# A change to a kernel

A Trainium2 kernel in raw Bass. Each change is traced through the code before it is run; then its result is given, and at the end why.

## The inputs

From the reference program:

~~~python
kernel_name = 'mk_xattn_ffn_d2_seqx_r4_407cd9'
~~~

The reference program's inputs, by name, type and shape:

~~~text
x: float32 [2, 1024, 256]
ctx_1024: float32 [2, 77, 256]
L0_xattn_w_q: float32 [256, 256]
L0_xattn_w_kv: float32 [256, 32]
L0_xattn_w_concat: float32 [256, 256]
L0_ffn_router_w: float32 [8, 256]
L0_ffn_gate_w: float32 [8, 1024, 256]
L0_ffn_up_w: float32 [8, 1024, 256]
L0_ffn_down_w: float32 [8, 256, 1024]
L1_xattn_Wq: float32 [256, 256]
L1_xattn_bq: float32 [256]
L1_xattn_Wk: float32 [256, 256]
L1_xattn_bk: float32 [256]
L1_xattn_Wv: float32 [256, 256]
L1_xattn_bv: float32 [256]
L1_ffn_gate_w: float32 [8, 256]
L1_ffn_w1: float32 [8, 256, 256]
L1_ffn_w2: float32 [8, 256, 256]
L1_ffn_w3: float32 [8, 256, 256]
L1_ffn_w1s: float32 [1, 256, 256]
L1_ffn_w2s: float32 [1, 256, 256]
L1_ffn_w3s: float32 [1, 256, 256]
~~~

## The kernel

This version passes the check below. Parts that the changes do not touch are left out, as marked.

~~~python
import numpy as np
import concourse.bass as bass
from concourse import mybir
from contextlib import ExitStack
P = 128
D = 256
KC = D // P
BATCH, SEQ, NKEY = 2, 1024, 77
NT = BATCH * SEQ // P
GT = 4
NG = NT // GT
GW = GT * P
HEADS, DH = 16, 16
HG = 3
HU = 6
# ... lines 16 to 19 left out
NW = -(-UW // P)
# ... lines 21 to 27 left out
SG = FIRST[HG]
# ... lines 29 to 31 left out
FT = 256
ST = (NT * P * 2 + E * (FT - 1)) // FT
SH = ST * 2
ROWS = NT * P
SPAN = (2, 2, 1, 2, 2, 1, 2, 1) * 3
T0 = len(SPAN)
PAIRS, SINGLES = SPAN.count(2), SPAN.count(1)
BLOCKS = 2 * PAIRS + SINGLES
assert BLOCKS == (NT * P * 2 + E * (P - 1)) // P and SINGLES > E
SLOT = [SPAN[:t].count(2) if SPAN[t] == 2 else PAIRS + SPAN[:t].count(1) for t in range(T0)]
COL = [2 * s if s < PAIRS else PAIRS + s for s in SLOT]
COLS = BLOCKS + BLOCKS % 2
RING = 4
XRING = 8
TL = 4
AHEAD = 8
TOP = 2
YROWS = TOP * NT * P + ST * FT
F0, F1 = 1024, 256
G0 = F0 // (2 * P)
WB = 1024
NB0 = 6
EPS = 1e-5
class Count:
    def __init__(self, sem):
        self.sem, self.base, self.n, self.start = sem, 0, 0, 0
# ... lines 58 to 64 left out
        self.per, self.base, self.n = per, (i - first) * per + self.start, 0
    def leave(self, trips):
        assert self.n == self.per, (self.n, self.per)
        self.base, self.n = self.start + trips * self.per, 0
def build_program(nc, A):
# ... lines 70 to 72 left out
    ctx = ExitStack()
    with ctx:
# ... lines 75 to 87 stand in the diff
        iota_q = sb("iota_q", [P, P, TL], bf16)
        lane1 = sb("lane1", [P, 1])
        turn_q = sb("turn_q", [P, TOP, NT], bf16)
        rank_e = sb("rank_e", [P, NT, E])
        step_b = sb("step_b", [P, 2, E, E])
# ... lines 93 to 98 stand in the diff
        upperb = sb("upperb", [P, P], bf16)
        nege = sb("nege", [HU, UW])
# ... lines 101 to 113 left out
        vp32 = sb("vp32", [NKEY, BATCH, D])
        x_all = sb("x_all", [P, NT, D])
        lg = sb("lg", [P, NT, E])
        mhalf = sb("mhalf", [P, GT])
# ... lines 118 to 126 left out
            d.update({k: sem(f"n{n}_{k}") for k in ("var", "rstd", "xn", "mm", "hi", "lo")})
# ... lines 128 to 130 left out
        t1_32 = sb("t1_32", [P, 2, KC, GW], f32, keyed_rows)
        keyed_rows.close()
        na = norm_set("a", x_a, sb("t_hi_a", [P, KC, GW], f32r), sb("t_lo_a", [P, KC, GW], f32r))
        nb = norm_set("b", xnb[:, 0:GT, :], None, None)
        st1 = {k: sb(f"st1_{k}", [P, 2, GT, 6]) for k in "ab"}
        mv1 = {k: sb(f"mv1_{k}", [P, NG, GT, 2]) for k in "ab"}
        rs1 = {k: sb(f"rs1_{k}", [P, NG, GT]) for k in "ab"}
        nm1 = sb("nm1", [P, NG, GT])
# ... lines 139 to 163 left out
        fnd = sb("fnd", [P, COLS])
        eid_f = sb("eid_f", [P, T0])
        eid = [sb(f"eid{n}", [1, T0], i32) for n in range(2)]
        unused = sb("unused", [P, COLS])
        gat = [sb(f"gat{n}", [P, SH], i32) for n in range(2)]
        sca = [sb(f"sca{n}", [P, SH], i32) for n in range(2)]
# ... lines 170 to 172 left out
        mw_t = sb("mw_t", [P, T0])
# ... lines 174 to 210 left out
        xr = sb("xr", [P, 2, 2, D])
# ... lines 212 to 214 left out
        h_hi, h_lo = sb("h_hi", [P, G0, 2, FT], f32r), sb("h_lo", [P, G0, 2, FT], f32r)
        ye = sb("ye", [P, 2, 2, D])
        wr = sb("wr", [P, NB0, WB])
        t1 = ExitStack()
        pt1 = sb("pt1", [NKEY, 2, GT, P], f32, t1)
# ... lines 220 to 227 left out
        w_hi, w_lo = sb("w_hi", [P, NB0, WB], f32r), sb("w_lo", [P, NB0, WB], f32r)
# ... lines 229 to 231 left out
        tb_lo = [na["t_hi"], na["t_lo"]]
        def shared_part(h, g):
            at = slice(0, 2) if g == NG - 1 else slice(2, 4)
            return h[:, at, :, :].rearrange("p q j n -> p q (j n)")
# ... lines 236 to 250 stand in the diff
            return wr[:, TOP * (g - 2) + c, :].rearrange("p (t d) -> p t d", d=D)
        ps = ctx.enter_context(nc.psum_tensor("ps", [P, 8, 512], f32))
        x_first, x_in, c_in, w_in0, wc_in, l1_in, ws_in = sem("x_first"), sem("x_in"), sem("c_in"), sem("w_in0"), sem("wc_in"), sem("l1_in"), sem("ws_in")
        ident_ok, const_ok = sem("ident_ok"), sem("const_ok")
        pool_ch, dve_ch = sem("pool_ch"), sem("dve_ch")
        wk_ok, ctx_ok, kv_mm, kv_raw, kv_hi, kv_lo = (sem(n) for n in (
            "wk_ok", "ctx_ok", "kv_mm", "kv_raw", "kv_hi", "kv_lo"))
        ws0_hi, ws0_lo = sem("ws0_hi"), sem("ws0_lo")
# ... lines 259 to 262 left out
        dn_ok, dt_mm, rc_ok, wd_ok, bc_mm, rb_ok, a_ok, a_hs, a_ls = (sem(n) for n in ("dn_ok", "dt_mm", "rc_ok", "wd_ok", "bc_mm", "rb_ok", "a_ok", "a_hs", "a_ls"))
        cc_mm, x1_ok, xn_st, ht_mm = (sem(n) for n in ("cc_mm", "x1_ok", "xn_st", "ht_mm"))
        lg_mm, lg_ok = sem("lg_mm"), sem("lg_ok")
        rw_mm, rw_ok, nm0_ok, raw_mm, t32_ok = sem("rw_mm"), sem("rw_ok"), sem("nm0_ok"), sem("raw_mm"), sem("t32_ok")
        r0 = {k: sem(f"r_{k}") for k in ("sub", "exp", "msk", "mm", "hot", "inv", "eid", "tab", "top")}
        r1 = dict(r0)
        FIRST_ROUTE = dict(sub=2, exp=2, msk=2, mm=1, hot=2, inv=1, eid=1, tab=2, top=0)
        def at(r, k):
# ... lines 271 to 277 stand in the diff
            "sgu_mm", "ss_ok", "shf_ok", "sh_hi", "sh_lo", "sd_mm", "so_ok", "so_st"))
        def ffn_sems(n):
            d = {k: sem(f"f{n}_{k}") for k in ("w_hi", "w_lo", "xt_mm", "xt_hi", "xt_lo", "gu_mm",
                                               "silu", "h_mul", "h_hi", "h_lo", "d_mm", "y_ok")}
            if n == 0:
                d.update({k: [sem(f"f{n}_{k}{p}") for p in range(2)] for k in ("x_in", "y_st")})
            return d
        f0, f1 = ffn_sems(0), ffn_sems(1)
# ... lines 286 to 289 left out
        nm_ok = sem("nm_ok")
        passed = sem("passed")
        block = ctx.enter_context(nc.Block())
        def mm(out, w, x, start, stop):
            return nc.tensor.matmul(out, w, x, start=start, stop=stop, skip_group_check=True)
# ... lines 295 to 324 left out
        def group(t, g):
            return t[:, ds(g * GT, GT), :]
        def rows(t, g):
            return t[ds(g * GW, GW), :].rearrange("(t p) d -> p t d", p=P)
# ... lines 329 to 386 left out
        def parted(t, b):
            return turns_w.index((t, b)) + 1
        def halves(t, half=None):
            return sum(SPAN[:t]) + (SPAN[t] if half is None else half + 1)
        def parts_of(t, k):
            return sum((2, G0)[SPAN[i] - 1] for i in range(t)) + k + 1
# ... lines 393 to 398 left out
        def moved(t):
            return 16 * sum(SPAN[k] for k in range(t % 2, t + 1, 2))
# ... lines 401 to 403 left out
        def _(sp):
# ... lines 405 to 410 left out
            sp.dma_start(wraw[:, :, :], A["wq"]).then_inc(w_in0, 16)
            for g in range(1, NG):
                load_x(g)
            sp.dma_start(wraw2[:, :, :], A["wc"]).then_inc(wc_in, 16)
            sp.dma_start(rw[:, :, :, :], A["rw"]).then_inc(wc_in, 16)
            for dst, name in ((w1k, "w1k"), (w1qT, "w1qT"), (w1v, "w1v")):
                sp.dma_start(dst[:, :, :], A[name]).then_inc(l1_in, 16)
# ... lines 418 to 430 stand in the diff
                    sp.wait_ge(f0["w_lo"], parted(t - 1, b))
                sp.dma_start(wr[:, b, :], A["w0"][ds(e * (NB0 * P) + b * P, P), :]).then_inc(w_in[b], 16)
            expert = {}
            for t, b in turns_w:
                if t not in expert:
                    expert[t] = sp.value_load(eid[0][0:1, SLOT[t]:SLOT[t] + 1], min_val=0, max_val=E - 1)
                load0(t, b, expert[t])
# ... lines 438 to 455 stand in the diff
                    if t >= 2:
                        sp.wait_ge(lo, t - 1)
                    sp.dma_start(wr[:, 2 * (t % 2) + b, 0:n], A[name][ds(e * P, P), :]).then_inc(w_in[2 * (t % 2) + b], 16)
            def store_scaled(g, c):
                last = g == NG - 1
                sp.wait_ge(x3n_ok if last else xs_ok, 2 + c if last else TOP * g + c + 1)
                sp.dma_start(rows(xm_d, c * NG + g), xnb[:, g * GT:(g + 1) * GT, :] if c else once[g][:, :, :]).then_inc(xn_st, 16)
# ... lines 463 to 474 left out
            sp.wait_ge(wd_lo, T0)
            for t in range(T0 - RING, T0):
                sp.wait_ge(y1_st[t % RING], ring_sum(t, RING))
            for g in range(NG):
                load_y(y1_d, g, landed_late)
# ... lines 480 to 486 stand in the diff
            g = nc.gpsimd
            ch = Count(pool_ch)
            def link(ins):
                ins.then_inc(ch.sem, 1)
                pool.wait_ge(ch.sem, ch.up())
            def root(n, k):
                pool.wait_ge(n["var"], k + 1)
                alone(pool)
                rs = n["rs"][:, k % 2, :]
                link(g.tensor_scalar(rs, n["mv"][:, :, 1], EPS, None, ALU.add))
                g.tensor_tensor(rs, rs, mhalf[:, :], ALU.pow).then_inc(n["rstd"], 1)
# ... lines 498 to 504 stand in the diff
                            pattern=[[-1, HU], [0, NKEY]], channel_multiplier=1).then_inc(const_ok, 1)
            link(g.memset(bd[:, :], 1.0))
            link(g.affine_select(out=bd[:, :], in_=bd[:, :], compare_op=ALU.is_ge, fill=0.0, base=0,
                                 pattern=[[-DH, HU], [0, NKEY]], channel_multiplier=1))
            g.affine_select(out=bd[:, :], in_=bd[:, :], compare_op=ALU.is_ge, fill=0.0, base=DH - 1,
                            pattern=[[DH, HU], [0, NKEY]], channel_multiplier=-1).then_inc(const_ok, 1)
# ... lines 511 to 517 left out
            link(g.affine_select(out=rowm[:, :, :], in_=rowm[:, :, :], compare_op=ALU.is_ge, fill=0.0, base=0,
                                 pattern=[[P, NW], [-NKEY, HU]], channel_multiplier=1))
            g.affine_select(out=rowm[:, :, :], in_=rowm[:, :, :], compare_op=ALU.is_ge, fill=0.0, base=NKEY - 1,
                            pattern=[[-P, NW], [NKEY, HU]], channel_multiplier=-1).then_inc(const_ok, 1)
# ... lines 522 to 529 left out
            link(g.affine_select(out=upper[:, :], in_=ones[:, :], compare_op=ALU.is_gt, fill=0.0, base=0,
                                 pattern=[[1, P]], channel_multiplier=-1))
# ... lines 532 to 534 left out
            io = dict(allow_small_or_imprecise_dtypes=True)
# ... lines 536 to 543 left out
            g.iota(tile_b[:, 1, PAIRS:T0, :], pattern=[[-1, SINGLES], [0, E - 1]], base=SINGLES - 1, channel_multiplier=0, **io)
            g.iota(tile_b[:, 0, 0:PAIRS, :], pattern=[[2, PAIRS], [0, E - 1]], base=0, channel_multiplier=0, **io)
            link(g.iota(tile_b[:, 0, PAIRS:T0, :], pattern=[[1, SINGLES], [0, E - 1]], base=2 * PAIRS, channel_multiplier=0, **io))
# ... lines 547 to 553 stand in the diff
                if u >= 2:
                    pool.wait_ge(bc_mm, u - 1)
                g.tensor_copy(wide[:, u % 2, :, 0:h * DH].rearrange("p j (h d) -> p j h d", d=DH),
                              rec[:, u % 2, :, 0:h].rearrange("p j (h o) -> p j h o", o=1).to_broadcast([P, GT, h, DH])
                              ).then_inc(wd_ok, 1)
            def outputs_lo(k, c):
                pool.wait_ge(a_hs, KC * k + c + 1)
                g.tensor_tensor(a_lo[:, k % 2, c, :], a32[:, c, :], a_hi[:, k % 2, c, :], ALU.subtract).then_inc(a_ls, 1)
# ... lines 562 to 567 left out
            for b in range(SG * (NG + 2)):
                gr, st = divmod(b, SG)
# ... lines 570 to 590 left out
            def gather(t, src, f, col, n, span):
                for half in range(span):
                    alone(pool)
                    pool.indirect_dma_start(xr[:, t % 2, half, :], None, src,
                                            bass.IndirectOffsetOnAxis(ap=gat[n][:, col + half:col + half + 1], axis=0)
                                            ).then_inc(f["x_in"][t % 2], 16)
            def scatter(t, dst, f, col, n, span):
# ... lines 598 to 604 stand in the diff
            gather(1, xn_d, f0, COL[1], 0, SPAN[1])
            pool.wait_ge(r0["tab"], 2)
            for t in range(T0):
                if t + 2 < T0:
# ... lines 609 to 630 stand in the diff
                    ins = g.tensor_tensor(ws_lo[:, w, :, :], ws32[w], ws_hi[:, w, :, :], ALU.subtract)
                ins.then_inc(ws0_lo, 1)
            def last_rows():
                q, mv, rs = NG - 1, mv1["b"], rs1["b"]
                pool.wait_ge(nb["rstd"], 2 * NG)
# ... lines 636 to 640 left out
                pool.wait_ge(r1["top"], at(r1, "top") + 2)
                for c in range(TOP):
                    if c:
                        pool.wait_ge(nb["mm"], KC * NG)
                    for j in range(GT):
# ... lines 646 to 665 stand in the diff
            def gather1(t):
                if t >= XRING:
                    pool.wait_ge(f1["xt_mm"], t - XRING + 1)
# ... lines 669 to 687 left out
        def _(act):
            s = nc.scalar
            def copy(o, i):
                return s.activation(o, i, ACT.Copy)
# ... lines 692 to 739 left out
            def exponents(r, k):
                act.wait_ge(r["sub"], at(r, "sub") + k + 1)
                ts = chosen(r, k)
# ... lines 743 to 807 left out
            for j in range(GT):
                t = (NG - 1) * GT + j
                ins = s.activation(nb["x"][:, j, :], x_all[:, t, :], ACT.Identity, bias=nm1[:, 0, j:j + 1],
                                   scale=nb["rs"][:, (NG - 1) % 2, j:j + 1])
# ... lines 812 to 821 left out
            def y0(t):
# ... lines 823 to 826 left out
                for half in range(SPAN[t]):
                    act.wait_ge(f0["d_mm"], halves(t, half))
                    s.activation(ye[:, t % 2, half, :], ps[:, 4 + half, 0:D], ACT.Copy,
                                 scale=mw_t[:, SLOT[t]:SLOT[t] + 1]).then_inc(f0["y_ok"], 1)
# ... lines 831 to 875 left out
            def turned_h_hi(t, k):
                act.wait_ge(ht_mm, 2 * SPAN[:t].count(1) + k + 1)
                copy(h_hi[:, k, :, :].rearrange("p c n -> p (c n)"), ps[:, (5, 6 + t % 2)[k], :]).then_inc(f0["h_hi"], 1)
            for b in range(NB0):
                w0_hi(0, b)
            x_hi0(0)
# ... lines 882 to 892 stand in the diff
                act.wait_ge(ws_in, 48)
                for w in range(3):
                    ins = copy(ws_hi[:, w, :, :], ws32[w])
                ins.then_inc(ws0_hi, 1)
            def keyed(g):
                if g >= 2:
# ... lines 899 to 905 stand in the diff
                    act.wait_ge(p1_mm, g - 1)
                    act.wait_ge(x3_ok, GT * (g - 1))
# ... lines 908 to 922 left out
            def normed_rows(g):
                act.wait_ge(nm_ok, g + 1)
                for j in range(GT):
                    ins = s.activation(xnb[:, g * GT + j, :], x_all[:, g * GT + j, :], ACT.Identity, bias=nm1[:, g, j:j + 1],
                                       scale=rs1["b"][:, g, j:j + 1])
                ins.then_inc(nb["xn"], 1)
# ... lines 929 to 952 left out
            def scaled(g, c):
                act.wait_ge(r1["top"], at(r1, "top") + g // 2 + 1)
                if c:
                    act.wait_ge(nb["mm"], KC * (g + 1))
                else:
                    act.wait_ge(nb["xn"], NG + g + 1)
                for j in range(GT):
                    t = g * GT + j
# ... lines 961 to 994 stand in the diff
            def w1_hi(t, b):
                p, n = t % 2, (WB, WB // 2)[b]
                act.wait_ge(w_in[2 * p + b], 16 * (T0 + t // 2 + 1))
                copy(w_hi[:, 2 * p + b, 0:n], wr[:, 2 * p + b, 0:n]).then_inc((f1["w_hi"], wd_hi)[b], 1)
# ... lines 999 to 1049 left out
        def _(dve):
            v = nc.vector
            ch = Count(dve_ch)
            def link(ins):
                ins.then_inc(ch.sem, 1)
                dve.wait_ge(ch.sem, ch.up())
            def sub(o, a, b):
                return v.tensor_tensor(o, a, b, ALU.subtract)
# ... lines 1058 to 1150 left out
            def exceed(r, k):
                ts = chosen(r, k)
                link(v.tensor_reduce(mx[:, ts], lg[:, ts, :], AX.X, ALU.max))
                sub(pr[:, ts, :], lg[:, ts, :], b_tile(mx[:, ts])).then_inc(r["sub"], 1)
            def choose_first(r, k):
                ts = chosen(r, k)
                dve.wait_ge(r["sub"], at(r, "sub") + k + 1)
                link(v.scalar_tensor_tensor(key[:, ts, :], pr[:, ts, :], 0.0, rank_e[:, ts, :], ALU.is_equal, ALU.mult))
                link(v.tensor_reduce(mx[:, ts], key[:, ts, :], AX.X, ALU.max))
                link(v.tensor_tensor(oh[:, 0, ts, :], key[:, ts, :], b_tile(mx[:, ts]), ALU.is_equal))
            def choose_second(r, k):
                ts = chosen(r, k)
# ... lines 1163 to 1170 left out
            def scores_of(r, k):
                ts = chosen(r, k)
                link(v.tensor_reduce(top[:, 0, ts], ex[:, ts, :], AX.X, ALU.add))
                link(v.reciprocal(top[:, 0, ts], top[:, 0, ts]))
                v.tensor_tensor(top[:, 1, ts], top[:, 1, ts], top[:, 0, ts], ALU.mult).then_inc(r["top"], 1)
# ... lines 1176 to 1185 left out
                                b_tile(nb["rs"][:, g % 2, :]), ALU.mult).then_inc(lg_ok, 1)
# ... lines 1187 to 1215 left out
            for b in range(SG * (NG + 2)):
# ... lines 1217 to 1274 left out
                    choose_second(r0, 0)
                if b == 7:
# ... lines 1277 to 1283 stand in the diff
                        v.tensor_scalar(w1qT[:, e, :], w1qT[:, e, :], wq_mean[:, e:e + 1], D ** -0.5, ALU.subtract, ALU.mult)
                        v.tensor_copy(bq_rep[:, e, :], bq[:, e:e + 1].to_broadcast([P, P]))
# ... lines 1286 to 1293 left out
            def place(n, r):
# ... lines 1295 to 1333 left out
                for c in range(2):
                    v.tensor_scalar(oha[:, c, 0, :, :, :], oh_a[:, c, :, :, :], lane1[:, 0:1], None, ALU.mult)
                    v.tensor_tensor(oha[:, c, 1, :, :, :], oh_a[:, c, :, :, :], turned_row(turn_q[:, c, :], COLS), ALU.mult)
                    v.tensor_tensor(ohb[:, c, :, :, :], places(P), turned_row(sb_f[:, c, :], P), ALU.is_equal).then_inc(r["hot"], 1)
            def tables(n, r):
                found = ps[:, (2, 6)[n], 256:256 + 2 * COLS].rearrange("p (k q) -> p k q", k=2)
                dve.wait_ge(r["inv"], at(r, "inv") + 1)
# ... lines 1341 to 1348 stand in the diff
                link(v.reciprocal(wts[:, 0, :], mx[:, :]))
                link(v.tensor_tensor(wts[:, 1, :], top[:, 1, :], wts[:, 0, :], ALU.mult))
# ... lines 1351 to 1353 left out
                v.tensor_reduce(wsum[:, :], key[:, :, :].rearrange("p t e -> p e t"), AX.X, ALU.add).then_inc(ws_ok, 1)
# ... lines 1355 to 1384 left out
            def pair0(t):
                after = t > 0 and SPAN[t - 1] == 1
                for q in range(G0):
# ... lines 1388 to 1400 left out
                    sub(h_lo[:, q, :, :].rearrange("p c n -> p (c n)"), hf[:, q % 2, :],
                        h_hi[:, q, :, :].rearrange("p c n -> p (c n)")).then_inc(f0["h_lo"], 1)
# ... lines 1403 to 1406 left out
                w0_lo(t + 1, 3)
                x_lo0(t + 1)
# ... lines 1409 to 1423 stand in the diff
                for q in range(G0):
                    dve.wait_ge(f0["silu"], G0 * t + q + 1)
# ... lines 1426 to 1431 left out
                        if on:
                            w0_lo(t + 1, 0)
# ... lines 1434 to 1440 stand in the diff
            for b in range(2, NB0):
                w0_lo(0, b)
                if b == NB0 - 2:
                    x_lo0(0)
# ... lines 1445 to 1471 stand in the diff
                for j in range(GT):
                    ins = v.bn_stats(st1[k][:, q, j, :], x_all[:, g * GT + j, :])
# ... lines 1474 to 1485 stand in the diff
                dve.wait_ge(na["rstd"], NG + g + 1)
                if g >= 2:
                    dve.wait_ge(p1_mm, g - 1)
                    dve.wait_ge(l_exp, GT * (g - 1))
                for j in range(GT):
                    ins = v.scalar_tensor_tensor(p1[:, q, j, 0:NKEY], ps[:, 3 * q + 2, j * KP:j * KP + NKEY], rs1["a"][:, g, j:j + 1],
                                                 c0_b[:, batch_of(g), :], ALU.mult, ALU.add)
                link(ins)
                v.tensor_reduce(m1[:, q, :], p1[:, q, :, 0:NKEY], AX.X, ALU.max, negate=True).then_inc(l_max, 1)
            def residual1(g):
                dve.wait_ge(l_exp, GT * (g + 1))
                link(v.reciprocal(den1[:, g % 2, :], den1[:, g % 2, :]))
# ... lines 1498 to 1504 stand in the diff
                    dve.wait_ge(nb["hi"], KC * g + c + 1)
                    sub(tb_lo[g - 2][:, c, :], ps[:, banks_turned(g) + c, :], tb_hi[:, g - 2, c, :]).then_inc(nb["lo"], 1)
            def keep_logits1(g):
                dve.wait_ge(lg_mm, NG + g + 1)
                dve.wait_ge(nb["rstd"], NG + g + 1)
                v.tensor_tensor(group(lg, g), ps[:, 7, 0:P].rearrange("p (t e) -> p t e", t=GT)[:, :, 0:E],
                                b_tile(rs1["b"][:, g, :]), ALU.mult).then_inc(lg_ok, 1)
# ... lines 1512 to 1517 left out
            def shared_lo(g):
                for i in range(KC):
                    dve.wait_ge(sh_hi, KC * g + i + 1)
                    sub(shared_part(h_lo, g)[:, i, :], hfs[:, i, :], shared_part(h_hi, g)[:, i, :]).then_inc(sh_lo, 1)
            def add_shared(g, halves_=range(2)):
                for h in halves_:
# ... lines 1524 to 1566 stand in the diff
                p, n = t % 2, (WB, WB // 2)[b]
                dve.wait_ge((f1["w_hi"], wd_hi)[b], t + 1)
                sub(w_lo[:, 2 * p + b, 0:n], wr[:, 2 * p + b, 0:n], w_hi[:, 2 * p + b, 0:n]
                    ).then_inc((f1["w_lo"], wd_lo)[b], 1)
# ... lines 1571 to 1614 left out
            dve.wait_ge(sgu_mm, KC * 2)
# ... lines 1616 to 1622 stand in the diff
            gated(2)
# ... lines 1624 to 1635 left out
        def _(pe):
            T = nc.tensor
# ... lines 1638 to 1650 left out
            def block_rows(b):
# ... lines 1652 to 1656 left out
                                 c == 0, c == KC - 1)
# ... lines 1658 to 1664 stand in the diff
                                 c == 0, c == KC - 1)
# ... lines 1666 to 1752 left out
            def scores(b):
                u = UNIT[b]
                j = b - FIRST[u]
                w, bt = width(u, j), batch_of(u // HG)
# ... lines 1757 to 1765 left out
            def values(b):
                u = UNIT[b]
                j = b - FIRST[u]
                w, bt = width(u, j), batch_of(u // HG)
# ... lines 1770 to 1990 left out
            pe.wait_ge(c0_ok, 1)
# ... lines 1992 to 2019 stand in the diff
                                 c == 0, c == KC - 1)
                ins.then_inc(st_mm, 1)
            def turn_weights(g):
                pe.wait_ge(l_exp, GT * (g + 1))
                for j in range(GT):
                    ins = T.transpose(ps[0:NKEY, 3 * (g % 2) + 2, j * P:(j + 1) * P], p1[:, g % 2, j, 0:NKEY], ident[:, :])
                ins.then_inc(p1_mm, 1)
# ... lines 2027 to 2041 stand in the diff
                    ins.then_inc(raw_mm, 1)
            def turn_normed1(g):
                if g == NG - 1:
                    pe.wait_ge(x3n_ok, 1)
                else:
# ... lines 2047 to 2054 stand in the diff
                    ins.then_inc(nb["mm"], 1)
            def shared(g, i, parts=range(2)):
                if g == 0 and i == 0:
                    pe.wait_ge(nb["hi"], KC * 2)
                elif g == 1 and i == 0:
                    pe.wait_ge(nb["lo"], KC * 2)
# ... lines 2061 to 2092 left out
                ins.then_inc(sd_mm, 1)
            idle_products1(6)
# ... lines 2095 to 2128 stand in the diff
            count(r1, 6, 0)
            count(r1, 6, 1)
            turn_normed1(2)
            turn_normed1(3)
            pe.wait_ge(r1["eid"], at(r1, "eid") + 1)
# ... lines 2134 to 2256 left out
~~~

## The check

Each version is built for the chip and then run in the instruction-level simulator with its race detector on. The run must end, and the outputs must be finite and agree with the reference within bounds. A version can fail by a data race, a semaphore race, a deadlock, NaN or inf, wrong values, a read of memory that it has not written, or a refusal by the build. The simulator fills memory that was never written with NaN and refuses most reads of bytes that still belong to an earlier tile.

## Change 1, to the kernel above

~~~diff
--- before.py
+++ after.py
@@ -75,13 +75,12 @@
         sem = lambda name: ctx.enter_context(nc.semaphore(name))
         xn_d = nc.dram_tensor("xn_d", [TOP * NT * P, D], f32).ap()
         xm_d = nc.dram_tensor("xm_d", [TOP * NT * P, D], f32).ap()
-        y0_d = nc.dram_tensor("y0_d", [YROWS, D], f32).ap()
+        x1_d = nc.dram_tensor("x1_d", [(NT + 2) * P, D], f32).ap()
         y1_d = nc.dram_tensor("y1_d", [YROWS, D], f32).ap()
         out_d = A["out"]
         def sb(name, shape, dt=f32, stack=ctx):
             return stack.enter_context(nc.sbuf_tensor(name, shape, dt))
         ident = sb("ident", [P, P])
-        zrow = sb("zrow", [P, D])
         tok0 = sb("tok0", [P, NT])
         tok_of = sb("tok_of", [P, NT])
         tk = sb("tk", [P, 1])
@@ -93,6 +92,8 @@
         tile_b = sb("tile_b", [P, 2, T0, E - 1])
         keep_b = sb("keep_b", [P, 2, E])
         pad1 = sb("pad1", [P, COLS])
+        pad2 = sb("pad2", [P, COLS])
+        again = sb("again", [P, COLS])
         ones = sb("ones", [P, P])
         upper = sb("upper", [P, P])
         onesb = sb("onesb", [P, P], bf16)
@@ -236,15 +237,11 @@
         sgs, hfs = (wr[:, b, :].rearrange("p (c n) -> p c n", c=KC) for b in (4, 5))
         once = [na["x"][:, :, :]] + [b[:, :, :, :].rearrange("p a b n -> p (a b) n") for b in (ye, xr)]
         once += [sg[:, :, :].rearrange("p a (b n) -> p (a b) n", n=D)]
-        def landed_last(g, c):
-            if g < NG - 1:
-                return wr[:, TOP * g + c, :].rearrange("p (t d) -> p t d", d=D)
-            return xr[:, :, :, :].rearrange("p a b d -> p (a b) d") if c else na["x"][:, :, :]
         last_p = (T0 - 1) % 2
-        at_last = w_lo[:, 0:2, :].rearrange("p b (t q) -> p (b t) q", q=P)
+        at_last = w_lo[:, 0, :].rearrange("p (t q) -> p t q", q=P)
         y_hi, y_lo = xe_hi[:, last_p, 0, :], xe_lo[:, last_p, 0, :]
-        def bank_last(g):
-            return 3 if g == 1 else 6
+        def bank_last(g, h):
+            return ((6, 7), (2, 5))[g][h]
         def landed_late(g, c):
             if g < 2:
                 return xnb[:, (TOP * g + c) * GT:(TOP * g + c + 1) * GT, :]
@@ -271,7 +268,7 @@
             return FIRST_ROUTE[k] if r is r1 else 0
         ws_ok, ws_mm, mw_ok = sem("ws_ok"), sem("ws_mm"), sem("mw_ok")
         lt_mm, lt_cp, st_mm, x2d_ok = sem("lt_mm"), sem("lt_cp"), sem("st_mm"), sem("x2d_ok")
-        yl_in, x2_ok, x5_ok = [sem(f"yl_in{b}") for b in range(NG)], sem("x2_ok"), sem("x5_ok")
+        yl_in, x5_ok = [sem(f"yl_in{b}") for b in range(NG)], sem("x5_ok")
         l_max, l_exp, p1_mm, p1_ok, o1_mm, x3_ok, t1_ok, x3n_ok = (sem(n) for n in (
             "l_max", "l_exp", "p1_mm", "p1_ok", "o1_mm", "x3_ok", "t1_ok", "x3n_ok"))
         sgu_mm, ss_ok, shf_ok, sh_hi, sh_lo, sd_mm, so_ok, so_st = (sem(n) for n in (
@@ -418,13 +415,11 @@
             sp.dma_start(bk[:, :], A["bk"]).then_inc(l1_in, 16)
             sp.dma_start(bq[:, :], A["bq"]).then_inc(l1_in, 16)
             sp.dma_start(bv[:, :], A["bv"]).then_inc(l1_in, 16)
-            sp.wait_ge(ident_ok, 1)
-            sp.dma_start(y0_d[0:TOP * NT * P, :].rearrange("(a p) d -> p a d", p=P),
-                         zrow[:, :].rearrange("p (o d) -> p o d", o=1).to_broadcast([P, TOP * NT, D])).then_inc(l1_in, 16)
             with sp.Fori(0, NG) as g:
                 sp.wait_ge(nb["xn"], g + 1)
                 sp.dma_start(rows(xn_d, g), nb["x"][:, :, :]).then_inc(xn_st, 16)
                 sp.dma_start(rows(xn_d, g + NG), nb["x"][:, :, :]).then_inc(xn_st, 16)
+                sp.dma_start(rows(x1_d, g), group(x_all, g)).then_inc(so_st, 16)
             sp.wait_ge(r0["eid"], 1)
             def load0(t, b, e):
                 if t:
@@ -438,18 +433,18 @@
             def load_y(y_d, g, landing):
                 for c in range(TOP):
                     sp.dma_start(landing(g, c), rows(y_d, c * NG + g)).then_inc(yl_in[g], 16)
+            def load_sums(g):
+                sp.dma_start(x_all[:, g * GT:(g + 1) * GT, :], rows(x1_d, g)).then_inc(yl_in[g], 16)
             for t in (T0 - 2, T0 - 3):
                 sp.wait_ge(f0["y_st"][t % 2], moved(t))
-            sp.wait_ge(f0["w_lo"], parted(T0 - 1, G0 - 1))
             for g in range(2):
-                load_y(y0_d, g, landed_last)
-            sp.wait_ge(f0["w_lo"], parted(T0 - 1, NB0 - 1))
-            sp.wait_ge(f0["xt_mm"], T0)
-            for g in range(2, NG):
-                load_y(y0_d, g, landed_last)
+                load_sums(g)
             sp.wait_ge(f0["gu_mm"], G0 * T0)
             for w in range(3):
                 sp.dma_start(ws32[w], A["ws"][:, w, :, :]).then_inc(ws_in, 16)
+            sp.wait_ge(f0["y_st"][(T0 - 1) % 2], moved(T0 - 1))
+            for g in range(2, NG):
+                load_sums(g)
             def load1(t):
                 e = sp.value_load(eid[1][0:1, SLOT[t]:SLOT[t] + 1], min_val=0, max_val=E - 1)
                 for b, (name, n, lo) in enumerate((("w1gu", WB, f1["w_lo"]), ("w1d", WB // 2, wd_lo))):
@@ -480,7 +475,7 @@
             for g in range(NG):
                 sp.wait_ge(x5_ok, g + 1)
                 sp.dma_start(rows(out_d, g), group(x_all, g)).then_inc(so_st, 16)
-            for s, v in ((so_st, 16 * NG), (xn_st, 64 * NG)):
+            for s, v in ((so_st, 32 * NG), (xn_st, 64 * NG)):
                 sp.wait_ge(s, v)
         @block.gpsimd
         def _(pool):
@@ -498,7 +493,6 @@
             link(g.memset(ones[:, :], 1.0))
             g.affine_select(out=ident[:, :], in_=ones[:, :], compare_op=ALU.is_equal, fill=0.0, base=0,
                             pattern=[[1, P]], channel_multiplier=-1)
-            g.memset(zrow[:, :], 0.0)
             g.memset(mhalf[:, :], -0.5).then_inc(ident_ok, 1)
             link(g.memset(nege[:, :], -1.0))
             g.affine_select(out=nege[:, :], in_=nege[:, :], compare_op=ALU.is_equal, fill=0.0, base=0,
@@ -547,7 +541,8 @@
             g.tensor_scalar(tile_b[:, 0, :, :], tile_b[:, 0, :, :], 0.5, None, ALU.mult)
             g.iota(iota_m[:, :, :], pattern=[[0, T0], [1, E]], base=E - 1, channel_multiplier=0, **io)
             g.iota(tok0[:, :], pattern=[[P, NT]], base=1, channel_multiplier=0, **io)
-            g.iota(pad1[:, :], pattern=[[P, COLS]], base=TOP * NT * P + 1, channel_multiplier=1, **io).then_inc(const_ok, 1)
+            g.iota(pad1[:, :], pattern=[[P, COLS]], base=TOP * NT * P + 1, channel_multiplier=1, **io)
+            g.iota(pad2[:, :], pattern=[[0, COLS // 2], [P, 2]], base=NT * P + 1, channel_multiplier=1, **io).then_inc(const_ok, 1)
             def widen(u):
                 h = HEADS_OF[u]
                 pool.wait_ge(rc_ok, u + 1)
@@ -598,7 +593,7 @@
                 for half in range(span):
                     alone(pool)
                     pool.indirect_dma_start(dst, bass.IndirectOffsetOnAxis(ap=sca[n][:, col + half:col + half + 1], axis=0),
-                                            ye[:, t % 2, half, :], None).then_inc(f["y_st"][t % 2], 16)
+                                            ye[:, t % 2, half, :], None, compute_op=ALU.add).then_inc(f["y_st"][t % 2], 16)
             pool.wait_ge(r0["tab"], 1)
             pool.wait_ge(xn_st, 32 * NG)
             gather(0, xn_d, f0, COL[0], 0, SPAN[0])
@@ -609,22 +604,24 @@
                     pool.wait_ge(f0["xt_mm"], t + 1)
                     pool.wait_ge(f0["x_in"][t % 2], moved(t))
                     gather(t + 2, xn_d, f0, COL[t + 2], 0, SPAN[t + 2])
+                if t:
+                    pool.wait_ge(f0["y_st"][(t - 1) % 2], moved(t - 1))
+                else:
+                    pool.wait_ge(so_st, 16 * NG)
                 if t == T0 - 1:
-                    continue
+                    for k in range(2):
+                        pool.wait_ge(yl_in[k], 16)
                 pool.wait_ge(f0["y_ok"], halves(t))
-                if t >= 2:
-                    pool.wait_ge(f0["y_st"][t % 2], moved(t - 2))
-                scatter(t, y0_d, f0, COL[t], 0, SPAN[t])
-            def sum_experts(g):
-                pool.wait_ge(yl_in[g], 32)
-                link(nc.gpsimd.tensor_tensor(landed_last(g, 0), landed_last(g, 0), landed_last(g, 1), ALU.add))
-            def add_experts(g):
-                pool.wait_ge(x2d_ok, g + 1)
-                x2g = x_all[:, g * GT:(g + 1) * GT, :]
-                nc.gpsimd.tensor_tensor(x2g, x2g, landed_last(g, 0), ALU.add).then_inc(x2_ok, 1)
+                scatter(t, x1_d, f0, COL[t], 0, SPAN[t])
             def root_of(n, k, gr):
                 pool.wait_ge(n["var"], NG + gr + 1)
-                g.tensor_tensor(rs1[k][:, gr, :], rs1[k][:, gr, :], mhalf[:, :], ALU.pow).then_inc(n["rstd"], 1)
+                rs = rs1[k][:, gr, :]
+                link(g.tensor_scalar(rs, mv1[k][:, gr, :, 1], EPS, None, ALU.add))
+                g.tensor_tensor(rs, rs, mhalf[:, :], ALU.pow).then_inc(n["rstd"], 1)
+            def shift_of(gr):
+                pool.wait_ge(nb["rstd"], NG + gr + 1)
+                link(g.tensor_tensor(nm1[:, gr, :], mv1["b"][:, gr, :, 0], rs1["b"][:, gr, :], ALU.mult))
+                g.tensor_scalar(nm1[:, gr, :], nm1[:, gr, :], -1.0, None, ALU.mult).then_inc(nm_ok, 1)
             def shared_parts():
                 pool.wait_ge(ws0_hi, 3)
                 for w in range(3):
@@ -646,20 +643,15 @@
                         t = (NG - 1) * GT + j
                         ins = g.tensor_scalar(xnb[:, t, :] if c else once[NG - 1][:, j, :], xnb[:, t, :], top[:, c, t:t + 1], None, ALU.mult)
                     ins.then_inc(x3n_ok, 1)
-            sum_experts(1)
-            sum_experts(2)
-            root_of(na, "a", 0)
-            add_experts(1)
-            sum_experts(3)
-            root_of(na, "a", 1)
-            add_experts(2)
-            add_experts(3)
-            root_of(na, "a", 2)
+            for gr in range(NG):
+                root_of(na, "a", gr)
             root_of(nb, "b", 0)
+            shift_of(0)
             shared_parts()
-            root_of(na, "a", 3)
             for gr in range(1, NG):
                 root_of(nb, "b", gr)
+                if gr < NG - 1:
+                    shift_of(gr)
             last_rows()
             pool.wait_ge(r1["tab"], at(r1, "tab") + 1)
             pool.wait_ge(xn_st, 64 * NG)
@@ -882,11 +874,12 @@
             for t in range(T0):
                 (single0, pair0)[SPAN[t] - 1](t)
             def last_hi(t):
-                act.wait_ge(f0["y_st"][t % 2], moved(t - 2))
                 act.wait_ge(f0["d_mm"], halves(t, 0))
                 mean = mw_t[:, SLOT[t]:SLOT[t] + 1]
-                s.activation(ye[:, t % 2, 0, :], ps[:, 4, 0:D], ACT.Copy, scale=mean)
-                s.activation(y_hi, ps[:, 4, 0:D], ACT.Copy, scale=mean).then_inc(f0["y_ok"], 1)
+                s.activation(y_hi, ps[:, 4, 0:D], ACT.Copy, scale=mean).then_inc(f0["h_hi"], 1)
+                act.wait_ge(f0["y_st"][t % 2], moved(t - 2))
+                act.wait_ge(f0["h_lo"], parts_of(t, 1) + 1)
+                s.activation(ye[:, t % 2, 0, :], ps[:, 4, 0:D], ACT.Copy, scale=mean).then_inc(f0["y_ok"], 1)
             last_hi(T0 - 1)
             s.activation(warm[:, :], zpad[:, :], ACT.Exp)
             def shared_weights_hi():
@@ -899,7 +892,7 @@
                     act.wait_ge(st_mm, g - 1)
                 for c in range(KC):
                     act.wait_ge(na["mm"], KC * (NG + g) + c + 1)
-                    copy(t1_32[:, g % 2, c, :], ps[:, 3 * (g % 2) + c, :]).then_inc(t1_ok, 1)
+                    copy(t1_32[:, g % 2, c, :], ps[:, c, :]).then_inc(t1_ok, 1)
             def weigh(g):
                 act.wait_ge(l_max, g + 1)
                 if g >= 2:
@@ -961,34 +954,35 @@
                     ins = s.activation(xnb[:, t, :] if c else once[g][:, j, :], xnb[:, t, :], ACT.Copy, scale=top[:, c, t:t + 1])
                 ins.then_inc(xs_ok, 1)
             keyed(0)
+            keyed(1)
+            shared_weights_hi()
+            keyed(2)
             weigh(0)
-            keyed(1)
             turned1(0)
+            keyed(3)
             weigh(1)
             turned1(1)
-            keyed(2)
             raw_rows(0)
-            shared_weights_hi()
             copy_logits1(0)
-            keyed(3)
             weigh(2)
             turned1(2)
             raw_rows(1)
             weigh(3)
             copy_logits1(1)
             turned1(3)
+            normed_rows(0)
             raw_rows(2)
-            normed_rows(0)
             copy_logits1(2)
+            normed_rows(1)
             exponents(r1, 0)
-            normed_rows(1)
             raw_rows(3)
             normed_turned(0)
             copy_logits1(3)
             normed_turned(1)
             exponents(r1, 1)
+            scaled(0, 0)
             normed_rows(2)
-            for k in range(TOP * (NG - 1)):
+            for k in range(1, TOP * (NG - 1)):
                 scaled(k // TOP, k % TOP)
             normed_turned(2)
             normed_turned(3)
@@ -1277,7 +1271,7 @@
                     dve.wait_ge(ws0_hi, 2)
                     sub(wc_lo[:, :, :], wraw2[:, :, :], wc_hi[:, :, :]).then_inc(ws0_lo, 1)
                 if b == NBLK + 4:
-                    dve.wait_ge(l1_in, 112)
+                    dve.wait_ge(l1_in, 96)
                     link(v.tensor_reduce(wq_mean[:, :], w1qT, AX.X, ALU.add))
                     link(v.tensor_scalar(wq_mean[:, :], wq_mean[:, :], 1.0 / D, None, ALU.mult))
                     for e in range(KC):
@@ -1341,8 +1335,13 @@
                 link(v.tensor_copy(fnd[:, :], found[:, 0, :]))
                 link(v.scalar_tensor_tensor(fnd[:, :], found[:, 1, :], float(P), fnd[:, :], ALU.mult, ALU.add))
                 v.tensor_scalar(gat[n][:, 0:COLS], fnd[:, :], -1.0, 0.0, ALU.add, ALU.max).then_inc(r["tab"], 1)
-                link(v.scalar_tensor_tensor(unused[:, :], fnd[:, :], 0.0, pad1[:, :], ALU.is_equal, ALU.mult))
-                v.scalar_tensor_tensor(sca[n][:, 0:COLS], fnd[:, :], -1.0, unused[:, :], ALU.add, ALU.add).then_inc(r["tab"], 1)
+                link(v.scalar_tensor_tensor(unused[:, :], fnd[:, :], 0.0, (pad2, pad1)[n][:, :], ALU.is_equal, ALU.mult))
+                if n == 0:
+                    v.tensor_scalar(again[:, :], fnd[:, :], float(NT * P), -float(NT * P), ALU.is_gt, ALU.mult)
+                    link(v.scalar_tensor_tensor(unused[:, :], fnd[:, :], -1.0, unused[:, :], ALU.add, ALU.add))
+                    v.tensor_tensor(sca[n][:, 0:COLS], unused[:, :], again[:, :], ALU.add).then_inc(r["tab"], 1)
+                else:
+                    v.scalar_tensor_tensor(sca[n][:, 0:COLS], fnd[:, :], -1.0, unused[:, :], ALU.add, ALU.add).then_inc(r["tab"], 1)
             def sum_weights():
                 v.tensor_copy(n_e[:, :], ps[:, 0, NT * E:(NT + 1) * E])
                 link(v.tensor_scalar(mx[:, :], top[:, 1, :], 1.0, None, ALU.add))
@@ -1409,15 +1408,13 @@
                 if SPAN[t + 1] == 2:
                     w0_lo(t + 1, 4)
                     w0_lo(t + 1, 5)
-            def places_last(part):
-                ts = (slice(0, NT - GT), slice(NT - GT, NT))[part]
-                n = ts.stop - ts.start
-                if not part:
-                    col = fnd[:, COL[T0 - 1]:COL[T0 - 1] + 1]
-                    link(v.tensor_scalar(tk[:, :], col, float(NT * P), -float(NT * P), ALU.is_gt, ALU.mult))
-                    link(v.tensor_tensor(tk[:, :], tk[:, :], col, ALU.add))
-                    link(v.tensor_scalar(tok_of[:, :], tok0[:, :], tk[:, 0:1], -1.0, ALU.subtract, ALU.mult))
-                v.tensor_tensor(at_last[:, ts, :], iota_q[:, :, 0:1].rearrange("p q t -> p t q").to_broadcast([P, n, P]),
+            def places_last():
+                ts = slice(0, 2 * GT)
+                col = fnd[:, COL[T0 - 1]:COL[T0 - 1] + 1]
+                link(v.tensor_scalar(tk[:, :], col, float(NT * P), -float(NT * P), ALU.is_gt, ALU.mult))
+                link(v.tensor_tensor(tk[:, :], tk[:, :], col, ALU.add))
+                link(v.tensor_scalar(tok_of[:, ts], tok0[:, ts], tk[:, 0:1], -1.0, ALU.subtract, ALU.mult))
+                v.tensor_tensor(at_last[:, :, :], iota_q[:, :, 0:1].rearrange("p q t -> p t q").to_broadcast([P, 2 * GT, P]),
                                 b_tile(tok_of[:, ts], P), ALU.is_equal)
             def single0(t):
                 on = t + 1 < T0
@@ -1434,7 +1431,7 @@
                 if on:
                     x_lo0(t + 1)
                 else:
-                    places_last(0)
+                    places_last()
                 turned_h_lo(t, 1)
                 if on:
                     w0_lo(t + 1, 1)
@@ -1445,27 +1442,23 @@
             mean_weights()
             for t in range(T0):
                 (single0, pair0)[SPAN[t] - 1](t)
-            def add_rows(g):
-                dve.wait_ge(yl_in[g], 32)
-                x2g = x_all[:, g * GT:(g + 1) * GT, :]
-                for c in range(TOP):
-                    link(v.tensor_tensor(x2g, x2g, landed_last(g, c), ALU.add))
             def last_lo(t):
-                dve.wait_ge(f0["y_ok"], halves(t, 0))
-                sub(y_lo, ye[:, t % 2, 0, :], y_hi).then_inc(f0["h_lo"], 1)
+                dve.wait_ge(f0["h_hi"], parts_of(t, 1) + 1)
+                v.scalar_tensor_tensor(y_lo, ps[:, 4, 0:D], mw_t[:, SLOT[t]:SLOT[t] + 1], y_hi, ALU.mult, ALU.subtract).then_inc(f0["h_lo"], 1)
             def add_last_tile(g):
+                dve.wait_ge(yl_in[g], 16)
                 dve.wait_ge(f0["d_mm"], BLOCKS + g + 1)
                 for h in range(2):
                     x2t = x_all[:, g * GT + 2 * h:g * GT + 2 * h + 2, :]
-                    ins = v.tensor_tensor(x2t, ps[:, bank_last(g) + h, :].rearrange("p (t d) -> p t d", t=2), x2t, ALU.add)
+                    ins = v.tensor_tensor(x2t, ps[:, bank_last(g, h), :].rearrange("p (t d) -> p t d", t=2), x2t, ALU.add)
                 ins.then_inc(x2d_ok, 1)
             def statistics1(n, k, g):
                 q = g % 2
                 if k == "a":
-                    if g:
-                        dve.wait_ge(x2_ok, g)
+                    if g < 2:
+                        dve.wait_ge(x2d_ok, g + 1)
                     else:
-                        dve.wait_ge(x2d_ok, 1)
+                        dve.wait_ge(yl_in[g], 16)
                 if k == "b":
                     dve.wait_ge(x3_ok, GT * (g + 1))
                 alone(dve)
@@ -1474,12 +1467,7 @@
                 link(ins)
                 for j in range(GT):
                     ins = v.bn_aggr(mv1[k][:, g, j, :], st1[k][:, q, j, :])
-                link(ins)
-                v.tensor_scalar(rs1[k][:, g, :], mv1[k][:, g, :, 1], EPS, None, ALU.add).then_inc(n["var"], 1)
-            def shift_of(g):
-                dve.wait_ge(nb["rstd"], NG + g + 1)
-                v.scalar_tensor_tensor(nm1[:, g, :], mv1["b"][:, g, :, 0], -1.0, rs1["b"][:, g, :], ALU.mult, ALU.mult
-                                       ).then_inc(nm_ok, 1)
+                ins.then_inc(n["var"], 1)
             def top_of1(g):
                 q = g % 2
                 dve.wait_ge(st_mm, g + 1)
@@ -1498,7 +1486,7 @@
                 for j in range(GT):
                     dve.wait_ge(o1_mm, GT * g + 2 * (j // 2) + 2)
                     xt = x_all[:, g * GT + j, :]
-                    v.scalar_tensor_tensor(xt, ps[:, 3 * (g % 2) + j // 2, (j % 2) * D:(j % 2 + 1) * D],
+                    v.scalar_tensor_tensor(xt, ps[:, 3 + j // 2, (j % 2) * D:(j % 2 + 1) * D],
                                            den1[:, g % 2, j:j + 1], xt, ALU.mult, ALU.add).then_inc(x3_ok, 1)
             def normed_lo(g):
                 for c in range(KC):
@@ -1524,43 +1512,36 @@
                     dve.wait_ge(sd_mm, 2 * g + h + 1)
                     x2t = x_all[:, g * GT + 2 * h:g * GT + 2 * h + 2, :]
                     v.tensor_tensor(x2t, ps[:, bank_down(g, h), :].rearrange("p (t d) -> p t d", t=2), x2t, ALU.add).then_inc(so_ok, 1)
-            add_rows(0)
-            places_last(1)
             last_lo(T0 - 1)
             add_last_tile(0)
+            add_last_tile(1)
             statistics1(na, "a", 0)
-            add_last_tile(1)
+            statistics1(na, "a", 1)
             top_of1(0)
-            add_last_tile(2)
-            statistics1(na, "a", 1)
-            add_last_tile(3)
+            statistics1(na, "a", 2)
             top_of1(1)
+            statistics1(na, "a", 3)
             residual1(0)
-            statistics1(na, "a", 2)
             statistics1(nb, "b", 0)
+            top_of1(2)
             residual1(1)
-            top_of1(2)
-            statistics1(na, "a", 3)
-            shift_of(0)
             keep_logits1(0)
+            top_of1(3)
             statistics1(nb, "b", 1)
-            top_of1(3)
             residual1(2)
             keep_logits1(1)
             dve.wait_ge(lg_ok, NG + 2)
             exceed(r1, 0)
             statistics1(nb, "b", 2)
-            shift_of(1)
+            choose_first(r1, 0)
             residual1(3)
-            choose_first(r1, 0)
             keep_logits1(2)
-            shift_of(2)
             statistics1(nb, "b", 3)
             choose_second(r1, 0)
+            scores_of(r1, 0)
             keep_logits1(3)
             dve.wait_ge(lg_ok, 2 * NG)
             exceed(r1, 1)
-            scores_of(r1, 0)
             choose(r1, 1)
             place(1, r1)
             def w1_lo(t, b):
@@ -1616,7 +1597,7 @@
             for t in range(T0):
                 tile1(t)
             def add_last(g):
-                dve.wait_ge(yl_in[g], 64)
+                dve.wait_ge(yl_in[g], 48)
                 x5g = x_all[:, g * GT:(g + 1) * GT, :]
                 link(v.tensor_tensor(x5g, x5g, landed_late(g, 0), ALU.add))
                 v.tensor_tensor(x5g, x5g, landed_late(g, 1), ALU.add).then_inc(x5_ok, 1)
@@ -1658,7 +1639,7 @@
                 ins.then_inc(kv_mm, 1)
             pe.wait_ge(ident_ok, 1)
             def layer1_rows():
-                pe.wait_ge(l1_in, 112)
+                pe.wait_ge(l1_in, 96)
                 for e in range(KC):
                     for c in range(KC):
                         ins = mm(ps[:, 0, e * D:e * D + BATCH * NKEY], w1k[:, c, e * P:(e + 1) * P], ctxT[:, c, :],
@@ -1992,28 +1973,27 @@
             def last_tile(g):
                 if g == 0:
                     pe.wait_ge(f0["h_lo"], parts_of(T0 - 1, 1) + 1)
-                if g >= 2:
-                    pe.wait_ge(x2d_ok, 2 * g - 3)
                 for j in range(GT):
-                    out = ps[:, bank_last(g) + j // 2, (j % 2) * D:(j % 2 + 1) * D]
+                    out = ps[:, bank_last(g, j // 2), (j % 2) * D:(j % 2 + 1) * D]
                     mm(out, at_last[:, g * GT + j, :], y_hi, True, False)
                     ins = mm(out, at_last[:, g * GT + j, :], y_lo, False, True)
                 ins.then_inc(f0["d_mm"], 1)
             def turn_summed(g):
-                b = 3 * (g % 2)
-                if g == 0:
-                    pe.wait_ge(x2d_ok, 1)
+                if g < 2:
+                    pe.wait_ge(x2d_ok, g + 1)
                 else:
-                    pe.wait_ge(x2_ok, g)
-                if g >= 2:
-                    pe.wait_ge(x3_ok, GT * (g - 1))
+                    pe.wait_ge(yl_in[g], 16)
+                if g:
+                    pe.wait_ge(t1_ok, KC * g)
                 for c in range(KC):
                     for j in range(GT):
-                        ins = T.transpose(ps[:, b + c, j * P:(j + 1) * P], x_all[:, g * GT + j, c * P:(c + 1) * P], ident[:, :])
+                        ins = T.transpose(ps[:, c, j * P:(j + 1) * P], x_all[:, g * GT + j, c * P:(c + 1) * P], ident[:, :])
                     ins.then_inc(na["mm"], 1)
             def scores1(g):
                 bt = batch_of(g)
                 pe.wait_ge(t1_ok, KC * (g + 1))
+                if g == 0:
+                    pe.wait_ge(x2d_ok, 2)
                 for j in range(GT):
                     for c in range(KC):
                         ins = mm(ps[:, 3 * (g % 2) + 2, j * KP:j * KP + NKEY], t1_32[:, g % 2, c, j * P:(j + 1) * P], g32[:, c, bt, :],
@@ -2027,15 +2007,17 @@
             def values1(g):
                 bt = batch_of(g)
                 pe.wait_ge(p1_ok, g + 1)
+                if g:
+                    pe.wait_ge(x3_ok, GT * g)
                 for j in range(GT):
-                    mm(ps[:, 3 * (g % 2) + j // 2, (j % 2) * D:(j % 2 + 1) * D], pt1[:, g % 2, j, :], vp32[:, bt, :], True, True
+                    mm(ps[:, 3 + j // 2, (j % 2) * D:(j % 2 + 1) * D], pt1[:, g % 2, j, :], vp32[:, bt, :], True, True
                        ).then_inc(o1_mm, 1)
             def turn_raw1(g):
                 pe.wait_ge(x3_ok, GT * (g + 1))
                 if g:
                     pe.wait_ge(lg_ok, NG + g)
                 else:
-                    pe.wait_ge(x2d_ok, NG)
+                    pe.wait_ge(x2d_ok, 1)
                 for c in range(KC):
                     for j in range(GT):
                         ins = T.transpose(ps[:, 6 + c, j * P:(j + 1) * P], x_all[:, g * GT + j, c * P:(c + 1) * P], ident[:, :])
@@ -2047,8 +2029,10 @@
                     pe.wait_ge(nb["xn"], NG + g + 1)
                 if g >= 2:
                     pe.wait_ge(nb["hi"], KC * (g - 1))
+                elif g:
+                    pe.wait_ge(x3_ok, GT * NG)
                 else:
-                    pe.wait_ge(x3_ok, GT * (NG + g - 1))
+                    pe.wait_ge(t1_ok, KC * NG)
                 for c in range(KC):
                     for j in range(GT):
                         ins = T.transpose(ps[:, banks_turned(g) + c, j * P:(j + 1) * P], xnb[:, g * GT + j, c * P:(c + 1) * P], ident[:, :])
@@ -2095,34 +2079,32 @@
             last_tile(0)
             last_tile(1)
             turn_summed(0)
-            last_tile(2)
+            turn_summed(1)
             scores1(0)
-            turn_summed(1)
-            last_tile(3)
+            turn_summed(2)
+            scores1(1)
+            turn_summed(3)
             turn_weights(0)
-            scores1(1)
             values1(0)
+            scores1(2)
             turn_weights(1)
             turn_raw1(0)
-            turn_summed(2)
             values1(1)
-            scores1(2)
             logits(1, 0, 6)
-            turn_summed(3)
+            scores1(3)
             logits_turned(1, 0, 7)
-            scores1(3)
             turn_weights(2)
             turn_raw1(1)
             values1(2)
             logits(1, 1, 6)
+            turn_weights(3)
             logits_turned(1, 1, 7)
-            turn_weights(3)
             turn_raw1(2)
             values1(3)
             logits(1, 2, 6)
             logits_turned(1, 2, 7)
+            turn_raw1(3)
             turn_normed1(0)
-            turn_raw1(3)
             turn_normed1(1)
             logits(1, 3, 6)
             logits_turned(1, 3, 7)
~~~

### Trace

1. Hunks in order.
 - DRAM and SBUF: `y0_d` becomes `x1_d` with (16+2)*128 = 2304 rows; `zrow` goes; `pad2` and `again` arrive (160 bytes each).
 - Views: `landed_last` goes; `at_last` shrinks to `w_lo[:, 0, :]`; `bank_last` gives banks 6,7 and 2,5; `x2_ok` goes.
 - SP: no zero fill; `x_all` stored to `x1_d` on `so_st`; `load_sums` on `yl_in`; `so_st` total 128.
 - Pool: `pad2` iota; scatter adds; scatters are chained; the last tile is scattered too; roots gain EPS; `shift_of` moves here.
 - ACT: `last_hi` split; `keyed` reads banks 0,1; new order.
 - DVE: `l1_in` 96; `tables` folds second choices; `places_last`, `last_lo`, `add_last_tile`, `statistics1` change; `residual1` reads banks 3,4; new order.
 - PE: matching banks, waits and order.

2. Initial value. In the loop, `sp.wait_ge(nb["xn"], g + 1)` precedes the store of `group(x_all, g)`, so the summed rows exist. Pool waits `so_st` 64 before scatter 0. Only four DMAs can have incremented it by then, since the output stores come at the end. All 64 means all landed. The final total is 8*16 = 128 = `32*NG`, which fits.

3. `l1_in`: three weight loads and bk, bq, bv make 6*16 = 96. Both the DVE and PE waits say 96.

4. Indices. A first choice of token 5 has fnd = 6, `again` = 0, row 5. Its second choice has fnd = 2054, `again` = -2048, row 2054-1-2048 = 5. An unused place in an even column has fnd 0 and `pad2` = 2049+p, giving row 2048+p; an odd column gives 2176+p, at most 2303. All fit in 2304 rows. The iota pattern holds COLS/2*2 = 40 values on a 2-D output; `nege[:, :]` already takes such a two-step pattern. `again` is written one instruction before a linked one, and its reader comes after that completion wait.

5. Do rows repeat in one accumulate? The Trainium skill's DMA page says a repeated destination index in one DMA loses addends. One column belongs to one expert, a token's two choices name different experts, and padding differs by p. The halves of a pair are both in flight: `COL` of a pair is 2*s, so their padding uses different blocks, and their tokens differ. No repeat.

6. Do accumulates of different tiles overlap? The same page says an accumulate loses a write that lands in between. At t = 1 Pool waits `y_st[0]` 32, at t = 12 `y_st[1]` `moved(11)`, at t = 23 `y_st[0]` `moved(22)`. Each awaits the full count of the tile before. Ordered.

7. Padding rows 2048..2303 of `x1_d` are never stored by the four group copies, yet the add reads them. There are 39 blocks, 4992 places, for 4096 choices, so padding exists on any input. The sum there starts from unwritten DRAM. Do those rows reach anything? `load_sums` reads `rows(x1_d, g)`, rows up to 2047 only, and gathers read `xn_d`. The NaN stays in discarded rows. Whether the simulator objects to an accumulate's read of its own destination is not decided by printed lines. This stays the main open risk.

8. Does layer 1 also add into unzeroed `y1_d` through the changed `scatter`? It increments `f["y_st"][t % 2]`, which `ffn_sems(1)` does not make, and layer 1 waits on `y1_st[t % RING]`. So layer 1 appears to have its own scatter; that code is left out.

9. Last tile. SP waits `moved(22)` and `moved(21)`, then loads groups 0,1. Pool scatters tile 23 only after `yl_in[0]` and `yl_in[1]` reach 16. Groups 0,1 get tile 23 by the matmuls, groups 2,3 by loads after `moved(23)`. No group gets it twice, and none misses it. `at_last` needs 8*128 = 1024 columns, exactly `WB`.

10. `last_hi`: ACT waits d_mm, writes `y_hi`, increments h_hi to parts_of(23,1)+1. DVE waits for that, reads bank 4 (one PSUM input, legal) and increments h_lo. ACT then waits h_lo, so the two reads of bank 4 do not meet, as collision rules for one bank and quadrant require. y_ok then frees the scatter. No cycle.

11. Removed SP waits: `ident_ok`, `w_lo` and `xt_mm`. `gu_mm` at G0*T0 still stands before `ws32` and `load1`; it implies w_lo for gate/up blocks 0 to 3, which `load1` overwrites. The old `landed_last` filled wr and xr beside `ws32`, so `ws32` is not there. Its address is left out.

12. PSUM. `last_tile(1)` uses 2,5; DVE adds them before x2d_ok 2, which `scores1(0)` awaits. Banks 0,1: `turn_summed(1)` waits t1_ok 2, (3) waits 6. Banks 3,4: `values1(1)` waits x3_ok 4, (3) waits 12. `turn_raw1(0)` on 6,7 waits x2d_ok 1. `scores1(2)` on bank 2 follows p1_ok 1, waited by `values1(0)`; `scores1(3)` on bank 5 follows p1_ok 2. `turn_normed1(0)` waits t1_ok 8 and (1) x3_ok 16, matching banks 0,1 and 3,4 if `banks_turned` (left out) names them.

13. Queue orders. PE `turn_summed(3)` needs keyed(2), which needs st_mm 1 and `turn_summed(2)`: both earlier. ACT keyed(3) needs st_mm 2 from `scores1(1)`, before `turn_summed(3)`. DVE top_of1(2) needs st_mm 3, queued before `turn_weights(1)`. top_of1(3) needs `scores1(3)`, whose t1_ok 8 is met. `turn_weights(3)` needs weigh(3), after raw_rows(1), whose transposes are already queued. `turn_raw1(3)` needs x3_ok 16 and lg_ok 7; DVE gives both, since `logits_turned(1, 2, 7)` precedes. ACT scaled(0,0) needs top 1, now before exceed(r1, 1). Pool root b1 follows shared_parts, whose ws0_hi comes from ACT early. No cycle.

14. Is `once[1]` (`ye`) overwritten while scatter 23 reads it? `scaled(1, 0)` follows logits of all groups, which need `yl_in[2]`, loaded after `moved(23)`. Ordered.

15. Statistics: DVE stops writing `rs1`; Pool adds EPS under a link before the power. `nm1` = mean*rs*-1, all SBUF. `normed_rows(2)` needs nm_ok 3, and shifts 0,1,2 supply it. `add_last` waits 16+32 = 48.

16. No printed line gives a certain fault. The riskiest new access is the accumulate into padding rows, harmless to outputs because `load_sums` stops at row 2047. Overlap between accumulates is closed by `moved(t - 1)`. The forecast is a pass; NaN or an unwritten read on those rows is the leading alternative.

Verdict before the run: it passes the check (chance of passing: 64 in 100).

### Result

The version passed the check. It also gave the right result on a Trainium2 chip.

## Why change 1 passed

A near version failed with a data race:

~~~text
PsumBankConflict: PSUM bank conflict (core 0): PE WRITE(ps) and the earlier Activation READ(ps) both use PSUM bank 4, partitions 0-31, and nothing orders them: the earlier instruction is Activation instruction #555 and engine PE is only synchronized with Activation instructions through #554.
Prior Instruction I-4370 : ACT Activation wait:S[f0_h_lo]>=79 out=[dt.float32@ye_set+512:[[1024, 128], [1, 256]]] in=[dt.float32@ps_set+2048:[[4096, 128], [1, 256]], 0, dt.float32@mw_t_set+23:[[24, 128], [1, 1]], 0] func=ActivationFunctionType.Copy  update:S[f0_y_ok]++1
[cut]
~~~

From that version to this one:

~~~diff
--- before.py
+++ after.py
@@ -241,6 +241,6 @@
         at_last = w_lo[:, 0, :].rearrange("p (t q) -> p t q", q=P)
         y_hi, y_lo = xe_hi[:, last_p, 0, :], xe_lo[:, last_p, 0, :]
-        def bank_last(g):
-            return (6, 3)[g]
+        def bank_last(g, h):
+            return ((6, 7), (2, 5))[g][h]
         def landed_late(g, c):
             if g < 2:
@@ -1451,5 +1451,5 @@
                 for h in range(2):
                     x2t = x_all[:, g * GT + 2 * h:g * GT + 2 * h + 2, :]
-                    ins = v.tensor_tensor(x2t, ps[:, bank_last(g) + h, :].rearrange("p (t d) -> p t d", t=2), x2t, ALU.add)
+                    ins = v.tensor_tensor(x2t, ps[:, bank_last(g, h), :].rearrange("p (t d) -> p t d", t=2), x2t, ALU.add)
                 ins.then_inc(x2d_ok, 1)
             def statistics1(n, k, g):
@@ -1975,5 +1975,5 @@
                     pe.wait_ge(f0["h_lo"], parts_of(T0 - 1, 1) + 1)
                 for j in range(GT):
-                    out = ps[:, bank_last(g) + j // 2, (j % 2) * D:(j % 2 + 1) * D]
+                    out = ps[:, bank_last(g, j // 2), (j % 2) * D:(j % 2 + 1) * D]
                     mm(out, at_last[:, g * GT + j, :], y_hi, True, False)
                     ins = mm(out, at_last[:, g * GT + j, :], y_lo, False, True)
@@ -1993,4 +1993,6 @@
                 bt = batch_of(g)
                 pe.wait_ge(t1_ok, KC * (g + 1))
+                if g == 0:
+                    pe.wait_ge(x2d_ok, 2)
                 for j in range(GT):
                     for c in range(KC):
@@ -2008,6 +2010,4 @@
                 if g:
                     pe.wait_ge(x3_ok, GT * g)
-                else:
-                    pe.wait_ge(x2d_ok, 2)
                 for j in range(GT):
                     mm(ps[:, 3 + j // 2, (j % 2) * D:(j % 2 + 1) * D], pt1[:, g % 2, j, :], vp32[:, bt, :], True, True
~~~

The easiest place to break is bank 4 after `last_hi`. ACT reads it twice: into `y_hi`, then into `ye`. The second read waits for `h_lo` 79, the value that also releases PE's `last_tile(0)`. So PE is ordered after the first ACT read and DVE's read, but not after the second ACT read.

In the near version `bank_last(1)` was 3, so `bank_last(g) + j // 2` made `last_tile(1)` write banks 3 and 4. The message names the `ye` read and PE ordered only through #554. It cuts off the PE instruction, likely the `last_tile(1)` matmul into bank 4.

Here `((6, 7), (2, 5))[g][h]` keeps the last tile off bank 4. The next printed PE write there is in `values1(0)`. Before it, `turn_summed(1)` waits `t1_ok` 2, raised by `keyed(0)`, which ACT's strict FIFO queue runs after the `ye` read. Bank 2 now holds group 1's sums, and `scores1(0)` gained `pe.wait_ge(x2d_ok, 2)`; the older place in `values1(0)` would come after `scores1(0)` overwrites that bank, but `turn_summed(1)`, ahead of `scores1(0)` on PE, already waits for `x2d_ok` 2.

The rule comes from the message and the skill's PSUM page: a TensorE write and a ScalarE read of one bank and quadrant must be ordered.

The trace in hindsight. The forecast was right. Steps 2, 6, 9 and 12 carry it, but the reasons are incomplete. Step 10 orders the two reads of bank 4 against each other, and step 12 orders `values1(1)` and `values1(3)`. Neither orders PE's first rewrite of bank 4 after ACT's `ye` read, which is the near version's fault. The recount agrees: 39 blocks, 40 columns, `so_st` 128, `l1_in` 96, `t1_ok` 2 and 6. The pass settles the doubt in step 7: adding into the unwritten padding rows is accepted, and the chip result was right too. Step 8 and the place of `ws32` in step 11 rested on left-out lines, as did `banks_turned` in step 12.

To carry over. When a PSUM read is moved behind the semaphore that also releases the next PE writes, list every bank those writes touch, second half included, and find the wait that orders each write into the read's bank and quadrant after that read. When such an output changes bank, check that its release wait comes ahead of the first reuse of the new bank.
